# Causal attention and a chosen-expert linear layer, with layer norms and residuals

A Trainium2 kernel in raw Bass, and a series of changes to it. Each change is traced through the code, then its result is given.

The kernel walks `NU` units of 512 tokens. For each unit it normalises and projects the tokens, attends in four groups of four heads, and then applies the output projection and the chosen expert's linear layer. Every instruction is recorded by `put` in a list per engine, together with the semaphore tokens that it waits for, and `play` later issues each list in order. In `attend`, TensorE writes scores to `psS`, ScalarE writes their exponentials into three rotating `P` buffers, and TensorE multiplies these by `V` into `psO` and sums them into `psU`. Between those steps `fill` advances two generators that emit row maxima through `psM` and projections through `psW`, while `tick` releases work that was put off with `later`.

## The inputs

The reference program's inputs, by name, type and shape:

~~~text
L0_attn_x: float32 [4, 2048, 512]
L0_attn_Wq: float32 [512, 512]
L0_attn_bq: float32 [512]
L0_attn_Wk: float32 [512, 512]
L0_attn_bk: float32 [512]
L0_attn_Wv: float32 [512, 512]
L0_attn_bv: float32 [512]
L0_attn_Wp: float32 [512, 512]
L0_attn_bp: float32 [512]
L0_ffn_W: float32 [8, 512, 512]
L0_ffn_b: float32 [8, 512]
L0_ffn_logits: float32 [8]
L0_ffn_u: float32 [8]
~~~

## The kernel

This version passes the check below.

~~~python
import concourse.bass as bass
from concourse import mybir
from contextlib import ExitStack
def sandwich_block(nc, x, Wq, bq, Wk, bk, Wv, bv, Wp, bp, Wf, bf, logits, uni, cf, cb, out):
    F32 = mybir.dt.float32
    F16 = mybir.dt.float16
    BF16 = mybir.dt.bfloat16
    I32 = mybir.dt.int32
    U32 = mybir.dt.uint32
    ALU = mybir.AluOpType
    ACT = mybir.ActivationFunctionType
    AX = mybir.AxisListType
    RMAX = bass.bass_isa.ReduceOp.max
    NB, T, C = x.shape
    H, D = 16, 32
    NJ = T // 512
    NU = NB * NJ
    MW = 176
    T0 = (0, 168, 336)
    EPS = 1e-5
    XS = 256.0
    SM = float(2.0 ** 15)
    ctx = ExitStack()
    with ctx:
        def sb(name, shape, dt):
            return ctx.enter_context(nc.sbuf_tensor(name, shape, dt))
        WH = sb("WH", [128, 5, 4, 512], F16)
        WL = sb("WL", [128, 5, 4, 512], F16)
        KST = sb("KST", [128, H, 384 * NJ], F16)
        QST = sb("QST", [128, H, 512], F16)
        V = sb("V", [128, 3 * (NJ + 1), 512], F32)
        XB = sb("XB", [128, 4, 512], F32)
        XT = sb("XT", [128, 8, 512], F16)
        XTH, XTL = XT[:, 0:4, :], XT[:, 4:8, :]
        XP = sb("XP", [128, 2, 2, 512], F16)
        XC = sb("XC", [128, 8, 384], F16)
        XCH, XCL = XC[:, 0:4, :], XC[:, 4:8, :]
        QKH = sb("QKH", [128, 2, 512], F16)
        QKL = sb("QKL", [128, 2, 512], F16)
        SC = sb("SC", [128, 3, 512], F32)
        P = sb("P", [128, 3, 4, 512], F32)
        OTH = sb("OTH", [128, 4, 512], F16)
        OTL = sb("OTL", [128, 4, 512], F16)
        YX = sb("YX", [128, 4, 512], F32)
        XR = sb("XR", [128, 2, 512], F32)
        R3 = sb("R3", [128, 2, 512], BF16)
        ONB = sb("ONB", [128, 128], BF16)
        RC = sb("RC", [128, 2], F32)
        IDF = V[:, 13, 0:128]
        IDH = sb("IDH", [128, 128], F16)
        CB = sb("CB", [128, 128 + 96 + 3 * MW], BF16)
        ONES = sb("ONES", [128, 32], F32)
        MP = sb("MP", [128, NJ, 4, 4, 4], F32)
        MX = sb("MX", [128, 2, 4, 4], F32)
        MHL = sb("MHL", [128, 2, 4, 2, 4], F16)
        MROW = sb("MROW", [8, 2, 512], F16)
        STA = sb("STA", [128, 4, 4, 6], F32)
        MV = sb("MV", [128, 4, 4, 2], F32)
        RR = sb("RR", [128, 4, 3, 4], F32)
        NHALF = sb("NHALF", [128, 1], F32)
        BIA = sb("BIA", [128, 3, 4], F32)
        BIS = sb("BIS", [128, 2, 4], F32)
        WM = sb("WM", [128, 8], F32)
        WMA = sb("WMA", [128, 8], F32)
        PW = sb("PW", [128, 8], F32)
        BD = sb("BD", [128, 3], F32)
        SW = sb("SW", [128, 8], F32)
        SS = sb("SS", [128, 3], F32)
        CO = sb("CO", [128, 8], F32)
        EX = sb("EX", [128, 2], F32)
        G8 = XR[0:1, 0, 0:80].rearrange("p (k n) -> p k n", n=8)
        GI = XR[0:1, 1, 0:8].bitcast(U32)
        IDB = CB[:, 0:128]
        MASKM = CB[:, 128:224]
        MASKT = [CB[:, 224 + MW * i:224 + MW * (i + 1)] for i in range(3)]
        psS = ctx.enter_context(nc.psum_tensor("psS", [128, 2, 512], F32))
        psO = ctx.enter_context(nc.psum_tensor("psO", [128, 512], F32))
        psU = ctx.enter_context(nc.psum_tensor("psU", [128, 512], F32))
        psM = ctx.enter_context(nc.psum_tensor("psM", [128, 2, 512], F32))
        psW = ctx.enter_context(nc.psum_tensor("psW", [128, 2, 512], F32))
        sems, counts = {}, {}
        prog = {"pe": [], "act": [], "dve": [], "gp": [], "sp": []}
        def put(eng, fn, waits=(), sig=None):
            tok = None
            if sig:
                if sig not in sems:
                    sems[sig] = ctx.enter_context(nc.semaphore(sig))
                    counts[sig] = 0
                counts[sig] += 16 if eng == "sp" else 1
                tok = (sig, counts[sig])
            prog[eng].append((tuple(w for w in waits if w), fn, sig))
            return tok
        def play(eng, e):
            seen = {}
            for waits, fn, sig in prog[eng]:
                for s, v in waits:
                    if seen.get(s, 0) < v:
                        e.wait_ge(sems[s], v)
                        seen[s] = v
                i = fn(e)
                if sig:
                    i.then_inc(sems[sig], 16 if eng == "sp" else 1)
        def dma(o, i, waits=(), sig=None):
            return put("sp", lambda e: e.dma_start(o, i), waits, sig)
        def act(o, i, f, waits, sig, bias=0.0, scale=1.0):
            return put("act", lambda e: e.activation(o, i, f, bias=bias, scale=scale), waits, sig)
        def ts(eng, o, i, s1, s2, op0, op1, waits, sig):
            return put(eng, lambda e: e.tensor_scalar(o, i, s1, s2, op0, op1), waits, sig)
        def tt(eng, o, a, b, op, waits, sig):
            return put(eng, lambda e: e.tensor_tensor(o, a, b, op), waits, sig)
        def stt(o, a, s, b, op0, op1, waits, sig):
            return put("dve", lambda e: e.scalar_tensor_tensor(out=o, in0=a, scalar=s, in1=b, op0=op0, op1=op1),
                       waits, sig)
        def mm(o, l, r, start, stop, waits=(), sig=None):
            return put("pe", lambda e: e.matmul(o, l, r, start=start, stop=stop), waits, sig)
        def tr(o, i, ident, waits=(), sig=None):
            return put("pe", lambda e: e.transpose(o, i, ident), waits, sig)
        class St:
            pass
        st = St()
        st.w_free = [[], []]
        st.w_k = 0
        st.m_free = [[], [], []]
        st.m_at = 0
        st.sc_free = [[], []]
        st.sc_at = 0
        def load_x(u):
            b, j = divmod(u, NJ)
            st.x_in = [dma(XB[:, r, :], x[b, 512 * j + 128 * r:512 * j + 128 * r + 128, :], st.xb_free, f"d_x{r}")
                       for r in range(4)]
        st.xb_free = []
        load_x(0)
        dma(IDF, cf, sig="d_cf")
        dma(CB[:, :], cb, sig="d_cb")
        stage = [P[:, 0, :, :], P[:, 1, :, :], P[:, 2, :, :], V[:, 3:7, :], V[:, 7:11, :]]
        g8 = lambda k: G8[0:1, k, :]
        dl = dma(g8(0), logits[None, :], sig="d_lg")
        du = dma(g8(1), uni[None, :], sig="d_lu")
        dW = [dma(stage[n], w.rearrange("(k p) n -> p k n", p=128), sig=f"d_w{n}")
              for n, w in enumerate((Wq, Wk, Wv, Wp))]
        for n, b in enumerate((bq, bk)):
            for k in range(4):
                put("sp", lambda e, n=n, b=b, k=k: e.dma_start(
                    BIA[:, n, k:k + 1], b[128 * k:128 * k + 128].rearrange("(a d) -> d a", a=4),
                    allow_slow_non_contiguous=True), (), "d_b")
        db = put("sp", lambda e: e.dma_start(BIA[:, 2, :], bv.rearrange("(k p) -> p k", p=128),
                                             allow_slow_non_contiguous=True), (), "d_b")
        dbp = dma(V[:, 11, :], bp[None, :].broadcast_to([128, 512]), sig="d_bp")
        t = act(g8(2), g8(1), ACT.Ln, [du], "a_p")
        tln = act(g8(2), g8(2), ACT.Ln, [t], "a_p", scale=-1.0)
        t = put("dve", lambda e: e.max(g8(3), g8(0)), [dl], "v_p")
        t = ts("dve", g8(4), g8(0), G8[0:1, 3, 0:1], None, ALU.subtract, ALU.bypass, [t], "v_p")
        t = put("act", lambda e: e.activation(g8(5), g8(4), ACT.Exp, accum_out=G8[0:1, 6, 0:1]), [t], "a_p")
        t = act(G8[0:1, 6, 1:2], G8[0:1, 6, 0:1], ACT.Ln, [t], "a_p")
        t = ts("dve", g8(7), g8(4), G8[0:1, 6, 1:2], None, ALU.subtract, ALU.bypass, [t], "v_p")
        t = tt("dve", g8(7), g8(7), g8(2), ALU.subtract, [t, tln], "v_p")
        t = put("dve", lambda e: e.max(g8(8), g8(7)), [t], "v_p")
        t = put("dve", lambda e: e.max_index(GI[0:1, :], g8(8), g8(7)), [t], "v_p")
        pick = {}
        def load_expert(e):
            i = e.value_load(GI[0:1, 0:1], min_val=0, max_val=7)
            return e.dma_start(stage[4], Wf[bass.ds(i, 1), :, :].rearrange("a (k p) n -> p (a k) n", p=128))
        def load_expert_bias(e):
            i = e.value_load(GI[0:1, 0:1], min_val=0, max_val=7)
            return e.dma_start(V[:, 12, :], bf[bass.ds(i, 1), :].broadcast_to([128, 512]))
        dW.append(put("sp", load_expert, [t], "d_w4"))
        dbf = put("sp", load_expert_bias, [t], "d_bf")
        put("dve", lambda e: e.memset(ONES[:, :], 1.0), (), "v_c")
        idh = put("dve", lambda e: e.tensor_copy(IDH[:, :], IDF), [("d_cf", 16)], "v_c")
        put("dve", lambda e: e.memset(NHALF[:, :], -0.5), (), "v_c")
        put("dve", lambda e: e.memset(WM[:, :], 0.0), (), "v_c")
        put("dve", lambda e: e.memset(MP[:, :, :, :, :], -3.0e38), (), "v_c")
        put("dve", lambda e: e.memset(ONB[:, :], 1.0), (), "v_c")
        put("dve", lambda e: e.memset(R3[:, :, :], 0.0), (), "v_c")
        ready = put("dve", lambda e: e.memset(MX[:, :, :, :], 0.0), (), "v_c")
        one = lambda n: ONES[96:98, 0:1].rearrange("p (a n) -> p a n", a=1).broadcast_to([2, H, n])
        kconst = act(KST[96:98, :, 0:384], one(384), ACT.Copy, [ready], "a_k", scale=SM)
        st.xt_free = []
        st.xp_free = [[], []]
        st.xc_free = []
        st.qk_free = [[], []]
        st.qk_at = 0
        st.qst_free = [[], [], [], []]
        st.q_in = {}
        st.k_in = {}
        st.v_in = {}
        st.m_in = {}
        st.p_last, st.p_acc = 2, 0
        st.s_free = [None, None, None]
        st.s_at = 0
        st.o_free = []
        st.evac_free = []
        st.ot_free = []
        st.ot = {}
        st.yx_free = []
        st.xr_free = [[], []]
        st.mrow_free = [[], []]
        st.mhl_free = [None, None]
        st.mx_free = [None, None]
        st.m_count = 0
        st.pv_end = {}
        st.pend = None
        st.acc_tok = None
        st.later = []
        st.now = 0
        st.aged = {}
        GAP = 200
        KT = 650
        PROJ = 4 * KT
        TR = 700
        AGE = 3
        def moments(k, r, src, waits, scale):
            t = put("dve", lambda e: e.bn_stats(STA[:, k, r, :], src), waits, "v_ln")
            t = put("dve", lambda e: e.bn_aggr(MV[:, k, r, :], STA[:, k, r, :]), [t], "v_ln")
            ts("dve", RR[:, k, 2, r:r + 1], MV[:, k, r, 0:1], -1.0, None, ALU.mult, ALU.bypass, [t], "v_ln")
            t = ts("dve", RR[:, k, 0, r:r + 1], MV[:, k, r, 1:2], EPS, scale ** -2, ALU.add, ALU.mult, [t], "v_ln")
            return tt("gp", RR[:, k, 1, r:r + 1], RR[:, k, 0, r:r + 1], NHALF[:, :], ALU.pow, [t], "g_ln")
        def normed(k, r, o, i, waits):
            return ts("dve", o, i, RR[:, k, 2, r:r + 1], RR[:, k, 1, r:r + 1], ALU.add, ALU.mult, waits, "v_n")
        def later(n, fn):
            st.later.append((st.now + n, fn))
        def tick():
            st.now += 1
            due = [f for n, f in st.later if n <= st.now]
            st.later = [x for x in st.later if x[0] > st.now]
            for f in due:
                f()
        def until(cond):
            while not cond():
                yield None
        def transposed(r, tok):
            st.w_k ^= 1
            half = psW[:, st.w_k, :].bitcast(F16)
            for l in range(2):
                for kt in range(4):
                    tp = tr(half[:, 512 * l + 128 * kt:512 * l + 128 * kt + 128], XP[:, r % 2, l, 128 * kt:128 * kt + 128],
                            IDH[:, :], [idh, tok] + st.w_free[st.w_k], "p_w")
            st.xp_free[r % 2] = [tp]
            st.xt_in = act(XT[:, :, 128 * r:128 * r + 128], half.rearrange("p (k n) -> p k n", n=128), ACT.Copy,
                           [tp] + st.xt_free, "a_t")
            st.w_free[st.w_k] = [st.xt_in]
            yield TR, False
        class Turn:
            def __init__(self):
                self.n, self.sp = [None] * 4, [None] * 4
            def split(self, r):
                th = put("dve", lambda e: e.tensor_copy(XP[:, r % 2, 0, :], XB[:, r, :]),
                         [self.n[r]] + st.xp_free[r % 2], "v_n")
                later(1, lambda: self.low(r, th))
            def low(self, r, th):
                t = tt("gp", XP[:, r % 2, 1, :], XB[:, r, :], XP[:, r % 2, 0, :], ALU.subtract, [th], "g_p")
                st.xb_free = [t]
                self.sp[r] = (t, st.now + AGE)
            def early(self):
                for r in range(2):
                    yield from until(lambda: self.n[r])
                    self.split(r)
                yield 0, False
            def turned(self, after=lambda r: None):
                for r in range(4):
                    yield from until(lambda: self.sp[r] and st.now >= self.sp[r][1])
                    yield from transposed(r, self.sp[r][0])
                    after(r)
                    if r < 2:
                        yield from until(lambda: self.n[r + 2])
                        self.split(r + 2)
        def front(u):
            if u:
                load_x(u)
            st.turn1 = Turn()
            def first(r):
                t = moments(0, r, XB[:, r, :], [st.x_in[r], ready], XS)
                later(2, lambda: second(r, t))
            def second(r, t):
                st.turn1.n[r] = normed(0, r, XB[:, r, :], XB[:, r, :], [t])
            for r in range(4):
                later(2 * r + (8 if u else 1), lambda r=r: first(r))
            yield from st.turn1.early()
        def ln1():
            left = [0, 1, 2, 3]
            def gather(r):
                v4 = XT[:, :, 128 * r:128 * r + 128].rearrange("p k (g f) -> p k g f", f=4)[:, :, :, 0:3]
                v3 = XC[:, :, 96 * r:96 * r + 96].rearrange("p k (g f) -> p k g f", f=3)
                st.xc_in = act(v3, v4, ACT.Copy, [st.xt_in] + st.xc_free, "a_x")
                left.remove(r)
            yield from st.turn1.turned(lambda r: later(1, lambda: gather(r)))
            yield from until(lambda: not left)
            yield GAP, False
        def proj3(n, lh, ll, rh, rl, waits, bias=None):
            st.w_k ^= 1
            i = 0
            for kt in range(4):
                if kt:
                    yield KT * n // 512, True
                for l, r in ((lh, rh), (ll, rh), (lh, rl)):
                    end = i == 11 and bias is None
                    st.w_tok = mm(psW[:, st.w_k, 0:n], l(kt), r(kt), i == 0, end, list(waits) + st.w_free[st.w_k] if i == 0 else (),
                                  "p_w" if end else None)
                    i += 1
            if bias is not None:
                st.w_tok = mm(psW[:, st.w_k, 0:n], ONB[0:65, :], R3[0:65, bias, :], False, True, [fold], "p_w")
        def project_qk(u, mt, which):
            j = u % NJ
            n = 384 if which else 512
            c = slice(128 * mt, 128 * mt + 128)
            rh, rl = ((XCH, XCL) if which else (XTH, XTL))
            yield from proj3(n, lambda kt: WH[:, which, kt, c], lambda kt: WL[:, which, kt, c],
                             lambda kt: rh[:, kt, :], lambda kt: rl[:, kt, :], pe_ready + [st.xc_in, st.xt_in])
            tp = st.w_tok
            if which:
                st.xc_free = [tp]
            else:
                st.xt_free = [tp]
            i = st.qk_at % 2
            st.qk_at += 1
            ta = act(SC[:, 2, 0:n], psW[:, st.w_k, 0:n], ACT.Identity, [tp] + st.sc_free[0], "a_q",
                     bias=BIS[:, which, mt:mt + 1], scale=CO[:, which:which + 1])
            st.w_free[st.w_k] = [ta]
            yield KT * n // 512, False
            st.qk_done = False
            later(1, lambda: split_qk(u, mt, which, i, n, ta))
            yield from until(lambda: st.qk_done)
        def split_qk(u, mt, which, i, n, ta):
            j = u % NJ
            th = put("dve", lambda e: e.tensor_copy(QKH[:, i, 0:n], SC[:, 2, 0:n]), [ta] + st.qk_free[i], "v_q")
            tv = tt("gp", QKL[:, i, 0:n], SC[:, 2, 0:n], QKH[:, i, 0:n], ALU.subtract, [th], "g_q")
            st.sc_free[0] = [tv]
            st.qk_done = True
            rows = ((QKH, 0), (QKL, 32), (QKH, 64)) if which else ((QKH, 0), (QKH, 32), (QKL, 64))
            td = None
            for src, p0 in rows:
                dst = (KST[p0:p0 + 32, 4 * mt:4 * mt + 4, 384 * j:384 * j + 384] if which
                       else QST[p0:p0 + 32, 4 * mt:4 * mt + 4, :])
                td = dma(dst, src[:, i, 0:n], [tv] + st.qst_free[mt], f"d_{'qk'[which]}{mt}")
            st.qk_free[i] = [td]
            (st.k_in if which else st.q_in)[mt] = td
            st.aged[mt] = st.now + AGE
            if not which:
                st.at_qk = (u, mt)
        def project(u, mt):
            yield from project_qk(u, mt, 1)
            yield from project_qk(u, mt, 0)
        def project_qs(u):
            yield from project(u, 2)
            yield from project(u, 3)
        def project_v(u):
            vb = 3 * (u % (NJ + 1))
            for a in range(3):
                c = slice(128 * a, 128 * a + 128)
                yield from proj3(512, lambda kt: XCH[:, kt, c], lambda kt: XCL[:, kt, c],
                                 lambda kt: WH[:, 2, kt, :], lambda kt: WL[:, 2, kt, :], pe_ready + [st.xc_in])
                st.xc_free = [st.w_tok]
                tv = act(V[:, vb + a, :], psW[:, st.w_k, :], ACT.Copy, [st.w_tok, wv, st.pv_end.get(u - 2)] + ([fold] if u else []), "a_v",
                         scale=CO[:, 2:3])
                st.w_free[st.w_k] = [tv]
                st.v_in[u] = tv
                yield KT, False
        def chunks(w):
            out_, at = [], 0
            while w - at > 512:
                n = min(512, w - at - 96)
                out_.append((at, n))
                at += n
            out_.append((at, w - at))
            return out_
        def maxima_cost(u):
            j = u % NJ
            return 2 * GAP + 4 * sum(n // 2.4 for r in range(4) for _, n in chunks(384 * j + 96 * (r + 1)))
        def mslot():
            k = st.m_at % 2
            st.m_at += 1
            return k, st.m_free[k]
        def maxima(u, g):
            j = u % NJ
            tv = None
            yield from until(lambda: st.now >= st.aged[g])
            first = [st.q_in[g], st.k_in[g]] + pe_ready
            i = st.m_count % 2
            st.m_count += 1
            for r in range(4):
                for a in range(4):
                    h = 4 * g + a
                    cs = chunks(384 * j + 96 * (r + 1))
                    for ci, (c0, n) in enumerate(cs):
                        k, fr = mslot()
                        last = ci == len(cs) - 1
                        tp = mm(psM[:, k, 0:n], QST[0:96, h, 128 * r:128 * r + 128], KST[0:96, h, c0:c0 + n],
                                True, not last, first + fr, None if last else "p_m")
                        if last:
                            tp = mm(psM[:, k, n - 96:n], IDB, MASKM, False, True, (), "p_m")
                        tv = put("dve", lambda e, k=k, n=n, r=r, a=a, ci=ci: e.tensor_reduce(
                            MP[:, j, r, a, ci:ci + 1], psM[:, k, 0:n], AX.X, ALU.max), [tp, ready], "v_m")
                        st.m_free[k] = [tv]
                        yield n // 2.4, False
            tm = put("dve", lambda e: e.tensor_reduce(
                MX[:, i, :, :].rearrange("p r a -> p (r a)"), MP[:, j, :, :, :].rearrange("p r a c -> p (r a) c"),
                AX.X, ALU.max), [tv, st.mx_free[i]], "v_m")
            th = ts("dve", MHL[:, i, :, 0, :], MX[:, i, :, :], -1.0 / SM, None, ALU.mult, ALU.bypass,
                    [tm, st.mhl_free[i]], "v_m")
            tv = stt(MHL[:, i, :, 1, :], MX[:, i, :, :], -1.0 / SM, MHL[:, i, :, 0, :], ALU.mult, ALU.subtract,
                     [th], "v_m")
            st.mx_free[i] = tv
            yield GAP, False
            k, fr = mslot()
            half = psM[0:8, k, 0:256].bitcast(F16)
            for r in range(4):
                tp = tr(half[:, 128 * r:128 * r + 128], MHL[:, i, r, :, :].rearrange("p l a -> p (l a)"), IDH[:, :],
                        [tv] + fr, "p_m")
            st.mhl_free[i] = tp
            ta = act(MROW[:, i, :], half, ACT.Copy, [tp] + st.mrow_free[i], "a_m")
            st.m_free[k] = [ta]
            for l in range(2):
                td = dma(QST[96 + l:97 + l, 4 * g:4 * g + 4, :], MROW[4 * l:4 * l + 4, i, :],
                         [ta, ready] + st.qst_free[g], f"d_m{g}")
            st.mrow_free[i] = [td]
            st.m_in[g] = td
            yield 0, False
        def on_pe(j, sb_):
            return sb_ >= 3 * j or sb_ % 2 == 1
        def attend(u, g, fill):
            j = u % NJ
            nsb = 3 * j + 3
            rest = [i for i in range(3) if i != st.p_acc]
            acc = [i for i in rest if i != st.p_last][0]
            ring = [st.p_last, st.p_acc]
            st.p_acc = acc
            for sb_ in range(nsb):
                dg = sb_ - 3 * j
                t0 = T0[dg] if dg >= 0 else 0
                buf = acc if sb_ == 0 else ring[(sb_ - 1) % 2]
                st.p_last = buf
                te = added = None
                before = st.acc_tok
                for a in range(4):
                    k = st.s_at % 2
                    st.s_at += 1
                    h = 4 * g + a
                    tp = mm(psS[:, k, t0:512], KST[0:98, h, 128 * sb_:128 * sb_ + 128], QST[0:98, h, t0:512],
                            True, dg < 0, [st.q_in[g], st.k_in[g], st.m_in[g], st.s_free[k], kconst],
                            "p_qk" if dg < 0 else None)
                    if dg >= 0:
                        tp = mm(psS[:, k, t0:t0 + MW], IDB, MASKT[dg], False, True, (), "p_qk")
                    te = act(P[:, buf, a, t0:512], psS[:, k, t0:512], ACT.Exp, [tp] + st.p_free[buf], "a_e",
                             scale=EX[:, 1:2])
                    st.s_free[k] = te
                    if sb_ and not on_pe(j, sb_):
                        added = tt("gp", P[:, acc, a, :], P[:, acc, a, :], P[:, buf, a, :], ALU.add,
                                   [te, st.acc_pv, st.acc_te, before], "g_s")
                    fill()
                    if a == 1 and st.pend:
                        pv(st.pend)
                        fill()
                if added:
                    st.acc_tok = added
                st.qst_free[g] = [tp]
                if st.pend:
                    sums(st.pend, fill)
                st.pend = (u, g, sb_, t0, buf, acc, nsb, te, added)
        def rows_sum(buf, t0, start, stop, waits):
            for a in range(4):
                tp = mm(psU[32 * a:32 * a + 32, t0:512], ONES[:, :], P[:, buf, a, t0:512], start, stop, waits,
                        "p_u" if a == 3 else None)
            return tp
        def pv(item):
            u, g, sb_, t0, buf, acc, nsb, te, added = item
            j = u % NJ
            first, last = sb_ == 0, sb_ == nsb - 1
            vb = 3 * ((u - j + sb_ // 3) % (NJ + 1)) + sb_ % 3
            if first:
                st.u_on = False
                st.acc_tok = None
            tp = None
            for a in range(4):
                h = 4 * g + a
                tp = mm(psO[32 * a:32 * a + 32, t0:512], V[:, vb, 32 * h:32 * h + 32], P[:, buf, a, t0:512],
                        first, last, [te, st.v_in[u]] + (st.o_free if first else []), "p_pv" if a == 3 else None)
            if first:
                st.acc_pv = tp
                st.acc_te = te
            st.pv_tok = tp
        def sums(item, fill):
            u, g, sb_, t0, buf, acc, nsb, te, added = item
            j = u % NJ
            first, last = sb_ == 0, sb_ == nsb - 1
            tp = st.pv_tok
            st.p_free[buf] = [tp]
            if first and j:
                pass
            elif on_pe(j, sb_):
                if sb_ == 3 * j + 1 and j:
                    tu = rows_sum(acc, 0, not st.u_on, False, [st.acc_tok or st.acc_te] + st.o_free)
                    st.p_free[acc] = [tu]
                    st.u_on = True
                tu = rows_sum(buf, t0, not st.u_on, last, [te] + st.o_free)
                st.u_on = True
                st.p_free[buf] = [tu]
                st.u_tok = tu
                fill()
            else:
                st.p_free[buf] = [tp, added]
            if last:
                st.pv_end[u] = tp
                st.o_free = []
                evacuate(u, g, tp, st.u_tok)
        def evacuate(u, g, to, tu):
            t1 = act(SC[:, 0, :], psU[:, :], ACT.Copy, [tu] + st.evac_free, "a_o")
            t2 = act(SC[:, 1, :], psO[:, :], ACT.Copy, [to], "a_o", scale=SS[:, 2:3])
            st.o_free = [t2]
            def invert(i):
                c = slice(128 * i, 128 * i + 128)
                t = put("dve", lambda e: e.reciprocal(SC[:, 0, c], SC[:, 0, c]), [t1], "v_o")
                later(1, lambda: invert(i + 1) if i < 3 else scale(t))
            def scale(t):
                t = tt("gp", SC[:, 1, :], SC[:, 1, :], SC[:, 0, :], ALU.mult, [t, t2], "g_o")
                later(1, lambda: high(t))
            def high(t):
                t = act(OTH[:, g, :], SC[:, 1, :], ACT.Copy, [t] + st.ot_free, "a_o")
                later(1, lambda: low(t))
            def low(t):
                t = tt("gp", OTL[:, g, :], SC[:, 1, :], OTH[:, g, :], ALU.subtract, [t], "g_o")
                st.evac_free = [t]
                st.ot[u, g] = t
            later(2, lambda: invert(0))
        def finish_a(u):
            b, j = divmod(u, NJ)
            yield from until(lambda: (u, 3) in st.ot)
            age = st.now + AGE
            yield from until(lambda: st.now >= age)
            xrow = lambda r: x[b, 512 * j + 128 * r:512 * j + 128 * r + 128, :]
            xr = [dma(XR[:, r, :], xrow(r), st.xr_free[r], f"d_r{r}") for r in range(2)] + [None, None]
            st.turn2 = Turn()
            xb_free = st.xb_free
            def zeroth(r, t):
                t = moments(1, r, YX[:, r, :], [t], 1.0)
                later(2, lambda: first(r, t))
            def first(r, t):
                t = normed(1, r, YX[:, r, :], YX[:, r, :], [t])
                t = tt("gp", YX[:, r, :], YX[:, r, :], XR[:, r % 2, :], ALU.add, [t, xr[r]], "g_r")
                st.xr_free[r % 2] = [t]
                if r < 2:
                    xr[r + 2] = dma(XR[:, r, :], xrow(r + 2), [t], f"d_r{r}")
                later(3, lambda: second(r, t))
            def second(r, t):
                t = moments(2, r, YX[:, r, :], [t], XS)
                later(2, lambda: third(r, t))
            def third(r, t):
                st.turn2.n[r] = normed(2, r, XB[:, r, :], YX[:, r, :], [t] + xb_free)
            for r in range(4):
                c = slice(128 * r, 128 * r + 128)
                yield from proj3(512, lambda kt: OTH[:, kt, c], lambda kt: OTL[:, kt, c],
                                 lambda kt: WH[:, 3, kt, :], lambda kt: WL[:, 3, kt, :], [st.ot[u, 3]], 0)
                st.ot_free = [st.w_tok]
                tv = act(YX[:, r, :], psW[:, st.w_k, :], ACT.Copy, [st.w_tok] + st.yx_free, "a_y", scale=CO[:, 3:4])
                st.w_free[st.w_k] = [tv]
                later(1, lambda r=r, tv=tv: zeroth(r, tv))
                yield KT, False
        def finish_t():
            yield from st.turn2.early()
            yield from st.turn2.turned()
        def finish_b(u):
            b, j = divmod(u, NJ)
            done = []
            def start(r, t):
                t = moments(3, r, XR[:, r % 2, :], [t], 1.0)
                later(2, lambda: rest(r, t))
            def rest(r, t):
                t = normed(3, r, XR[:, r % 2, :], XR[:, r % 2, :], [t])
                t = tt("gp", XR[:, r % 2, :], XR[:, r % 2, :], YX[:, r, :], ALU.add, [t], "g_r")
                st.yx_free = [t]
                st.xr_free[r % 2] = [dma(out[b, 512 * j + 128 * r:512 * j + 128 * r + 128, :], XR[:, r % 2, :], [t], f"d_o{r % 2}")]
                done.append(r)
            for r in range(4):
                c = slice(128 * r, 128 * r + 128)
                yield from until(lambda: len(done) >= r - 1)
                yield from proj3(512, lambda kt: XTH[:, kt, c], lambda kt: XTL[:, kt, c],
                                 lambda kt: WH[:, 4, kt, :], lambda kt: WL[:, 4, kt, :], [st.xt_in], 1)
                st.xt_free = [st.w_tok]
                tv = act(XR[:, r % 2, :], psW[:, st.w_k, :], ACT.Copy, [st.w_tok] + st.xr_free[r % 2], "a_y", scale=CO[:, 4:5])
                st.w_free[st.w_k] = [tv]
                later(1, lambda r=r, tv=tv: start(r, tv))
                yield KT, False
            yield from until(lambda: len(done) == 4)
        def drain(it):
            for _ in it:
                tick()
        def chain(*its):
            for it in its:
                yield from it
        def merge(*its):
            its, idle = list(its), 0
            while its:
                it = its.pop(0)
                hold = True
                while hold:
                    try:
                        r = next(it)
                    except StopIteration:
                        break
                    if r is None:
                        its.append(it)
                        idle += 1
                        if idle >= len(its):
                            yield None
                            idle = 0
                        break
                    idle = 0
                    hold = r[1]
                    if not hold:
                        its.append(it)
                    yield r
        class Filler:
            def __init__(self, it, cost, points, start=0.0, end=1.0):
                self.it = it
                self.at, self.begin, self.spent = 0, start * points, 0
                self.rate, self.owed = cost / max((end - start) * points, 1), 0.0
            def turn(self):
                self.at += 1
                self.idle = False
                if self.at > self.begin:
                    self.owed = min(self.owed + self.rate, 3 * self.rate + KT)
            def step(self):
                if self.it is None or self.idle or self.owed <= 0:
                    return False
                try:
                    r = next(self.it)
                    if r is None:
                        self.idle = True
                    else:
                        self.owed -= r[0]
                        self.spent += r[0]
                except StopIteration:
                    self.it = None
                return True
            def rest(self, need):
                while self.it is not None and not need():
                    self.owed = 1
                    self.idle = False
                    self.step()
                    tick()
        QK = KT * 3 + PROJ
        drain(front(0))
        drain(ln1())
        def pow2(o, i, waits):
            return ts("dve", o.bitcast(I32), i.bitcast(I32), 0x7F800000, None, ALU.bitwise_and, ALU.bypass,
                      waits, "v_p")
        def largest(ns, c):
            for n in ns:
                t = put("dve", lambda e, n=n: e.tensor_reduce(WM[:, n:n + 1], stage[n].rearrange("p k n -> p (k n)"),
                                                              AX.X, ALU.max, apply_absolute_value=True),
                        [dW[n], ready], "v_p")
            if ns[0] == 0:
                for n in range(3):
                    t = put("dve", lambda e, n=n: e.tensor_reduce(WM[:, 5 + n:6 + n], BIA[:, n, :], AX.X, ALU.max,
                                                                  apply_absolute_value=True), [db, ready], "v_p")
            t = put("gp", lambda e: e.partition_all_reduce(WMA[:, :], WM[:, :], 128, RMAX), [t], "g_c")
            t = ts("dve", WMA[:, :], WMA[:, :], 1e-18, None, ALU.max, ALU.bypass, [t], "v_p")
            t = pow2(PW[:, c], WMA[:, c], [t])
            t = put("dve", lambda e: e.reciprocal(SW[:, c], PW[:, c]), [t], "v_p")
            t = ts("dve", SW[:, c], SW[:, c], 2.0 ** 14, None, ALU.mult, ALU.bypass, [t], "v_p")
            return ts("dve", CO[:, c], PW[:, c], 2.0 ** -14, None, ALU.mult, ALU.bypass, [t], "v_p")
        def split_weights(n, t):
            wh, wl, w = WH[:, n, :, :], WL[:, n, :, :], stage[n]
            if n < 2:
                for k, m in [(k, m) for k in range(4) for m in range(4)]:
                    c = slice(128 * m, 128 * m + 128)
                    o = lambda t: t[:, k, c].rearrange("p (d a) -> p a d", a=4)
                    i = w[:, k, c].rearrange("p (a d) -> p a d", a=4)
                    w1 = act(o(wh), i, ACT.Copy, [t], "a_w", scale=SW[:, n:n + 1])
                    r = stt(o(wl), i, SW[:, n:n + 1], o(wh), ALU.mult, ALU.subtract, [w1], "v_w")
                return r
            f = lambda t: t.rearrange("p k n -> p (k n)")
            w1 = act(f(wh), f(w), ACT.Copy, [t], "a_w", scale=SW[:, n:n + 1])
            return stt(f(wl), f(w), SW[:, n:n + 1], f(wh), ALU.mult, ALU.subtract, [w1], "v_w")
        t = tsw = largest((0, 1, 2), slice(0, 3))
        t = stt(BD[:, :], WMA[:, 0:3], float(C), WMA[:, 5:8], ALU.mult, ALU.add, [t], "v_p")
        t = pow2(BD[:, :], BD[:, :], [t])
        t = put("dve", lambda e: e.reciprocal(SS[:, :], BD[:, :]), [t], "v_p")
        t0 = ts("dve", SS[:, 0:2], SS[:, 0:2], 2.0 ** 11, None, ALU.mult, ALU.bypass, [t], "v_p")
        t = ts("dve", SS[:, 2:3], SS[:, 2:3], 2.0 ** 14, None, ALU.mult, ALU.bypass, [t0], "v_p")
        t = ts("dve", CO[:, 5:8], CO[:, 0:3], 1.0 / XS, None, ALU.mult, ALU.bypass, [t], "v_p")
        t = tt("dve", CO[:, 0:2], CO[:, 5:7], SS[:, 0:2], ALU.mult, [t], "v_p")
        t = ts("dve", CO[:, 2:3], CO[:, 7:8], 1.0, None, ALU.mult, ALU.bypass, [t], "v_p")
        t = put("dve", lambda e: e.reciprocal(CO[:, 5:6], SS[:, 2:3]), [t], "v_p")
        for n in range(2):
            t = ts("dve", BIS[:, n, :], BIA[:, n, :], SS[:, n:n + 1], None, ALU.mult, ALU.bypass, [t], "v_p")
        t = tt("dve", EX[:, 0:1], SS[:, 0:1], SS[:, 1:2], ALU.mult, [t], "v_p")
        t = put("dve", lambda e: e.reciprocal(EX[:, 1:2], EX[:, 0:1]), [t], "v_p")
        tsc = ts("dve", EX[:, 1:2], EX[:, 1:2], float(D) ** -0.5, None, ALU.mult, ALU.bypass, [t], "v_p")
        split_weights(1, tsw)
        wqk = split_weights(0, tsw)
        pe_ready = [("d_cf", 16), ("d_cb", 16), ready, kconst, idh, wqk, tsc]
        drain(project(0, 0))
        wv = split_weights(2, tsw)
        st.p_free = [[wv], [wv], [wv]]
        drain(maxima(0, 0))
        drain(project_v(0))
        drain(project(0, 1))
        kconst = act(KST[96:98, :, 384:], one(384 * NJ - 384), ACT.Copy, [ready], "a_k", scale=SM)
        t = largest((3, 4), slice(3, 5))
        t = ts("dve", CO[:, 4:5], CO[:, 4:5], 1.0 / XS, None, ALU.mult, ALU.bypass, [t], "v_p")
        tsc = tt("dve", CO[:, 3:4], CO[:, 3:4], CO[:, 5:6], ALU.mult, [t], "v_p")
        split_weights(3, tsc)
        split_weights(4, tsc)
        rounded = V[0:65, 14, 0:256].bitcast(BF16)
        bvb = V[:, 13, :].rearrange("p (k n) -> p k n", k=4)
        t = put("dve", lambda e: e.tensor_copy(bvb, BIA[:, 2, :].rearrange("p (k o) -> p k o", o=1).broadcast_to([128, 4, 128])),
                [db, idh], "v_f")
        st.w_k ^= 1
        for kt in range(4):
            tp = mm(psW[:, st.w_k, :], bvb[:, kt, :], stage[3][:, kt, :], kt == 0, kt == 3, [t, dW[3]] + st.w_free[st.w_k], "p_w")
        t = tt("dve", V[:, 11, :], V[:, 11, :], psW[:, st.w_k, :], ALU.add, [tp, dbp], "v_f")
        st.w_free[st.w_k] = [t]
        trc = put("dve", lambda e: e.reciprocal(RC[:, :], CO[:, 3:5]), [tsc], "v_f")
        for n, (b_, tb) in enumerate(((V[0:65, 11, :], t), (V[0:65, 12, :], dbf))):
            t1 = ts("dve", b_, b_, RC[0:65, n:n + 1], None, ALU.mult, ALU.bypass, [tb, trc], "v_f")
            for row in (0, 32, 64):
                tf = put("dve", lambda e, b_=b_, n=n, row=row: e.tensor_copy(R3[row:row + 1, n, :], b_[row:row + 1, :]),
                         [t1, ready], "v_f")
                if row < 64:
                    t2 = put("dve", lambda e, b_=b_: e.tensor_copy(rounded, b_), [t1, tf], "v_f")
                    t1 = tt("dve", b_, b_, rounded, ALU.subtract, [t2], "v_f")
        fold = tf
        slow, cost = [], 0
        for u in range(NU):
            j = u % NJ
            nsb = 3 * j + 3
            more = u + 1 < NU
            for g in range(4):
                need = lambda: True
                if g == 0:
                    slow.append(merge(project_qs(u), finish_a(u - 1)) if u else project_qs(u))
                    cost += 2 * QK + (4 * PROJ if u else 0)
                    need = lambda: st.at_qk == (u, 3)
                if g == 1:
                    if u:
                        slow.append(chain(finish_t(), merge(finish_b(u - 1), front(u + 1)) if more else finish_b(u - 1)))
                        cost += 4 * PROJ + 4 * TR
                    else:
                        slow.append(front(u + 1))
                if g == 2 and more:
                    slow += [ln1(), project(u + 1, 0)]
                    cost += 4 * TR + QK
                    need = lambda: st.at_qk == (u + 1, 0)
                if g == 3 and more:
                    slow += [project_v(u + 1), project(u + 1, 1)]
                    cost += 3 * PROJ + QK
                    need = lambda: st.at_qk == (u + 1, 1)
                fu, fg = (u, g + 1) if g < 3 else (u + 1, 0)
                n = 5 * nsb
                a = Filler(maxima(fu, fg) if fu < NU else None, maxima_cost(fu) if fu < NU else 0, n, 0.05, 0.95)
                b = Filler(chain(*slow), cost, n, 0.0, 0.9)
                def fill():
                    tick()
                    a.turn()
                    b.turn()
                    while a.step() | b.step():
                        pass
                attend(u, g, fill)
                a.rest(lambda: False)
                b.rest(need)
                cost = max(cost - b.spent, 0)
                slow = [b.it] if b.it is not None else []
        pv(st.pend)
        sums(st.pend, lambda: None)
        while st.later:
            tick()
        drain(chain(*slow))
        drain(finish_a(NU - 1))
        drain(finish_t())
        drain(finish_b(NU - 1))
        last = [(s, counts[s]) for s in counts if s.startswith("d_")]
        block = ctx.enter_context(nc.Block())
        @block.sync
        def _(e):
            play("sp", e)
            for s, v in last:
                e.wait_ge(sems[s], v)
        @block.gpsimd
        def _(e):
            play("gp", e)
        @block.scalar
        def _(e):
            play("act", e)
        @block.vector
        def _(e):
            play("dve", e)
        @block.tensor
        def _(e):
            play("pe", e)
_INS = ['L0_attn_x', 'L0_attn_Wq', 'L0_attn_bq', 'L0_attn_Wk', 'L0_attn_bk', 'L0_attn_Wv', 'L0_attn_bv',
        'L0_attn_Wp', 'L0_attn_bp', 'L0_ffn_W', 'L0_ffn_b', 'L0_ffn_logits', 'L0_ffn_u']
def kernel(**inputs):
    import numpy as _np
    import ml_dtypes as _ml
    import concourse.bacc as _bacc
    from concourse import mybir as _mybir
    from concourse.bass_utils import run_bass_kernel_spmd as _run
    nc = _bacc.Bacc("TRN2", target_bir_lowering=False, num_devices=1, dynamic_dma_scratch_size=1024)
    arrays, args = {}, []
    def give(name, a):
        arrays[f"in_{name}_dram"] = a
        args.append(nc.dram_tensor(f"in_{name}_dram", a.shape, _mybir.dt.from_np(a.dtype), kind="ExternalInput").ap())
    for name in _INS:
        give(name, _np.ascontiguousarray(inputs[name]))
    BIG = -1.0e38
    cb = _np.zeros((128, 128 + 96 + 3 * 176), _np.float32)
    cb[:, 0:128] = _np.eye(128)
    key = _np.arange(384)
    tok = 4 * (key // 3) + key % 3
    cb[:, 128:224] = _np.where(tok[None, 0:96] > _np.arange(128)[:, None], BIG, 0.0)
    for i, t0 in enumerate((0, 168, 336)):
        cb[:, 224 + 176 * i:224 + 176 * (i + 1)] = _np.where(
            tok[128 * i:128 * i + 128, None] > t0 + _np.arange(176)[None, :], BIG, 0.0)
    give("cf", _np.eye(128, dtype=_np.float32))
    give("cb", cb.astype(_ml.bfloat16))
    shape = inputs['L0_attn_x'].shape
    args.append(nc.dram_tensor("out_0_dram", shape, _mybir.dt.float32, kind="ExternalOutput").ap())
    sandwich_block(nc, *args)
    r = _run(nc, [arrays], core_ids=[0])
    return r.results[0]["out_0_dram"]
~~~

## The check

Each version is built for the chip and then run in the instruction-level simulator with its race detector on. The run must end, and the outputs must be finite and agree with the reference within bounds. A version can fail by a data race (a PSUM bank conflict among them), a semaphore race, a deadlock, NaN or inf, wrong values, a read of memory that it has not written, or a refusal by the build. The simulator fills memory that was never written with NaN and refuses most reads of bytes that still belong to an earlier tile.

## Change 1, to the kernel above

~~~diff
--- before.py
+++ after.py
@@ -76,8 +76,8 @@
         psS = ctx.enter_context(nc.psum_tensor("psS", [128, 2, 512], F32))
         psO = ctx.enter_context(nc.psum_tensor("psO", [128, 512], F32))
         psU = ctx.enter_context(nc.psum_tensor("psU", [128, 512], F32))
-        psM = ctx.enter_context(nc.psum_tensor("psM", [128, 2, 512], F32))
-        psW = ctx.enter_context(nc.psum_tensor("psW", [128, 2, 512], F32))
+        psM = ctx.enter_context(nc.psum_tensor("psM", [128, 3, 512], F32))
+        psW = ctx.enter_context(nc.psum_tensor("psW", [128, 512], F32))
         sems, counts = {}, {}
         prog = {"pe": [], "act": [], "dve": [], "gp": [], "sp": []}
         def put(eng, fn, waits=(), sig=None):
@@ -229,16 +229,15 @@
             while not cond():
                 yield None
         def transposed(r, tok):
-            st.w_k ^= 1
-            half = psW[:, st.w_k, :].bitcast(F16)
+            half = psW[:, :].bitcast(F16)
             for l in range(2):
                 for kt in range(4):
                     tp = tr(half[:, 512 * l + 128 * kt:512 * l + 128 * kt + 128], XP[:, r % 2, l, 128 * kt:128 * kt + 128],
-                            IDH[:, :], [idh, tok] + st.w_free[st.w_k], "p_w")
+                            IDH[:, :], [idh, tok] + st.w_free, "p_w")
             st.xp_free[r % 2] = [tp]
             st.xt_in = act(XT[:, :, 128 * r:128 * r + 128], half.rearrange("p (k n) -> p k n", n=128), ACT.Copy,
                            [tp] + st.xt_free, "a_t")
-            st.w_free[st.w_k] = [st.xt_in]
+            st.w_free = [st.xt_in]
             yield TR, False
         class Turn:
             def __init__(self):
@@ -287,18 +286,17 @@
             yield from until(lambda: not left)
             yield GAP, False
         def proj3(n, lh, ll, rh, rl, waits, bias=None):
-            st.w_k ^= 1
             i = 0
             for kt in range(4):
                 if kt:
                     yield KT * n // 512, True
                 for l, r in ((lh, rh), (ll, rh), (lh, rl)):
                     end = i == 11 and bias is None
-                    st.w_tok = mm(psW[:, st.w_k, 0:n], l(kt), r(kt), i == 0, end, list(waits) + st.w_free[st.w_k] if i == 0 else (),
+                    st.w_tok = mm(psW[:, 0:n], l(kt), r(kt), i == 0, end, list(waits) + st.w_free if i == 0 else (),
                                   "p_w" if end else None)
                     i += 1
             if bias is not None:
-                st.w_tok = mm(psW[:, st.w_k, 0:n], ONB[0:65, :], R3[0:65, bias, :], False, True, [fold], "p_w")
+                st.w_tok = mm(psW[:, 0:n], ONB[0:65, :], R3[0:65, bias, :], False, True, [fold], "p_w")
         def project_qk(u, mt, which):
             j = u % NJ
             n = 384 if which else 512
@@ -313,9 +311,9 @@
                 st.xt_free = [tp]
             i = st.qk_at % 2
             st.qk_at += 1
-            ta = act(SC[:, 2, 0:n], psW[:, st.w_k, 0:n], ACT.Identity, [tp] + st.sc_free[0], "a_q",
+            ta = act(SC[:, 2, 0:n], psW[:, 0:n], ACT.Identity, [tp] + st.sc_free[0], "a_q",
                      bias=BIS[:, which, mt:mt + 1], scale=CO[:, which:which + 1])
-            st.w_free[st.w_k] = [ta]
+            st.w_free = [ta]
             yield KT * n // 512, False
             st.qk_done = False
             later(1, lambda: split_qk(u, mt, which, i, n, ta))
@@ -350,9 +348,9 @@
                 yield from proj3(512, lambda kt: XCH[:, kt, c], lambda kt: XCL[:, kt, c],
                                  lambda kt: WH[:, 2, kt, :], lambda kt: WL[:, 2, kt, :], pe_ready + [st.xc_in])
                 st.xc_free = [st.w_tok]
-                tv = act(V[:, vb + a, :], psW[:, st.w_k, :], ACT.Copy, [st.w_tok, wv, st.pv_end.get(u - 2)] + ([fold] if u else []), "a_v",
+                tv = act(V[:, vb + a, :], psW[:, :], ACT.Copy, [st.w_tok, wv, st.pv_end.get(u - 2)] + ([fold] if u else []), "a_v",
                          scale=CO[:, 2:3])
-                st.w_free[st.w_k] = [tv]
+                st.w_free = [tv]
                 st.v_in[u] = tv
                 yield KT, False
         def chunks(w):
@@ -367,7 +365,7 @@
             j = u % NJ
             return 2 * GAP + 4 * sum(n // 2.4 for r in range(4) for _, n in chunks(384 * j + 96 * (r + 1)))
         def mslot():
-            k = st.m_at % 2
+            k = st.m_at % 3
             st.m_at += 1
             return k, st.m_free[k]
         def maxima(u, g):
@@ -550,8 +548,8 @@
                 yield from proj3(512, lambda kt: OTH[:, kt, c], lambda kt: OTL[:, kt, c],
                                  lambda kt: WH[:, 3, kt, :], lambda kt: WL[:, 3, kt, :], [st.ot[u, 3]], 0)
                 st.ot_free = [st.w_tok]
-                tv = act(YX[:, r, :], psW[:, st.w_k, :], ACT.Copy, [st.w_tok] + st.yx_free, "a_y", scale=CO[:, 3:4])
-                st.w_free[st.w_k] = [tv]
+                tv = act(YX[:, r, :], psW[:, :], ACT.Copy, [st.w_tok] + st.yx_free, "a_y", scale=CO[:, 3:4])
+                st.w_free = [tv]
                 later(1, lambda r=r, tv=tv: zeroth(r, tv))
                 yield KT, False
         def finish_t():
@@ -575,8 +573,8 @@
                 yield from proj3(512, lambda kt: XTH[:, kt, c], lambda kt: XTL[:, kt, c],
                                  lambda kt: WH[:, 4, kt, :], lambda kt: WL[:, 4, kt, :], [st.xt_in], 1)
                 st.xt_free = [st.w_tok]
-                tv = act(XR[:, r % 2, :], psW[:, st.w_k, :], ACT.Copy, [st.w_tok] + st.xr_free[r % 2], "a_y", scale=CO[:, 4:5])
-                st.w_free[st.w_k] = [tv]
+                tv = act(XR[:, r % 2, :], psW[:, :], ACT.Copy, [st.w_tok] + st.xr_free[r % 2], "a_y", scale=CO[:, 4:5])
+                st.w_free = [tv]
                 later(1, lambda r=r, tv=tv: start(r, tv))
                 yield KT, False
             yield from until(lambda: len(done) == 4)
@@ -705,11 +703,10 @@
         bvb = V[:, 13, :].rearrange("p (k n) -> p k n", k=4)
         t = put("dve", lambda e: e.tensor_copy(bvb, BIA[:, 2, :].rearrange("p (k o) -> p k o", o=1).broadcast_to([128, 4, 128])),
                 [db, idh], "v_f")
-        st.w_k ^= 1
         for kt in range(4):
-            tp = mm(psW[:, st.w_k, :], bvb[:, kt, :], stage[3][:, kt, :], kt == 0, kt == 3, [t, dW[3]] + st.w_free[st.w_k], "p_w")
-        t = tt("dve", V[:, 11, :], V[:, 11, :], psW[:, st.w_k, :], ALU.add, [tp, dbp], "v_f")
-        st.w_free[st.w_k] = [t]
+            tp = mm(psW[:, :], bvb[:, kt, :], stage[3][:, kt, :], kt == 0, kt == 3, [t, dW[3]] + st.w_free, "p_w")
+        t = tt("dve", V[:, 11, :], V[:, 11, :], psW[:, :], ALU.add, [tp, dbp], "v_f")
+        st.w_free = [t]
         trc = put("dve", lambda e: e.reciprocal(RC[:, :], CO[:, 3:5]), [tsc], "v_f")
         for n, (b_, tb) in enumerate(((V[0:65, 11, :], t), (V[0:65, 12, :], dbf))):
             t1 = ts("dve", b_, b_, RC[0:65, n:n + 1], None, ALU.mult, ALU.bypass, [tb, trc], "v_f")
~~~

The change gives `psM` a third bank for `maxima`, reduces `psW` to one bank, and replaces the per-bank `st.w_free` lists by one list while their initial values stay. Two things are to be checked: whether every writer of `psW` waits for the previous group's reader without splitting an open accumulation group, and whether the initial `st.w_free` and three-entry `st.m_free` give `put` valid waits.

`proj3` puts `st.w_free` on the first matmul of a group; `transposed` and the bias fold put it on all of theirs. Each user then emits one reader, an `act` or the fold's `tt`, and stores its token in `st.w_free` before it next yields. The three yields inside `proj3` carry `True`, which `merge` takes as `hold = r[1]` and resumes the same generator; `chain` and `drain` never switch. The other filler, `maxima`, writes no PSUM tensor but `psM`, and no `later` callback emits a matmul. So one group at a time occupies the bank, and it opens after its predecessor was read.

`put` keeps `tuple(w for w in waits if w)`. The initial `[[], []]` adds two empty lists, both falsy and both dropped; the first reader replaces the value by a list of one token. `st.m_free` has three lists, so `st.m_at % 3` always finds one, and each slot's reduce or copy stores its token there. The PSUM tensors take 2 + 1 + 1 + 3 + 1 = 8 banks.

Verdict: it passes the check.

Result: the version passed the check.

## Change 2, on top of change 1

~~~diff
--- before.py
+++ after.py
@@ -118,8 +118,7 @@
         class St:
             pass
         st = St()
-        st.w_free = [[], []]
-        st.w_k = 0
+        st.w_free = []
         st.m_free = [[], [], []]
         st.m_at = 0
         st.sc_free = [[], []]
@@ -208,7 +207,7 @@
         KT = 650
         PROJ = 4 * KT
         TR = 700
-        AGE = 3
+        AGE = 5
         def moments(k, r, src, waits, scale):
             t = put("dve", lambda e: e.bn_stats(STA[:, k, r, :], src), waits, "v_ln")
             t = put("dve", lambda e: e.bn_aggr(MV[:, k, r, :], STA[:, k, r, :]), [t], "v_ln")
~~~

The change initializes `st.w_free` as one empty list, drops `st.w_k`, and raises `AGE` from 3 to 5 ticks. Two things are to be checked: whether every generator held by `until` on an age still receives the ticks that release it, and whether work delayed by the larger `AGE` is still emitted before `attend` and later stages use its tokens and buffers.

Ages are compared with `st.now`, which only `tick` advances. `fill` ticks and then calls both `turn` methods, which clear `idle` and add to `owed`; `rest` ticks after each `step`, `drain` after each item. The bound is fixed when set, so five ticks release any generator held on an age. No line reads `st.w_k`, and `[]` adds no wait.

`a.rest(lambda: False)` exhausts the next group's `maxima`, so `st.m_in` precedes its `attend`. `b.rest(need)` stops at `st.at_qk`, and `project_v` stands before `project(u + 1, 1)` in the chain.

`finish_a` has no such need, yet must read `OTH` before `high` of the next unit's group 0 overwrites it. With the fewest blocks, `nsb` = 3, `evacuate` runs at fill 6, `low` at 14, and the age ends at 19. That `attend` has 18 fills, so `finish_a` starts by fill 1 of group 1. Its 16 steps of 650, at 1,748 a fill, are out by fill 6; `high` comes at fill 13. Longer units start it inside group 0.

Verdict: it passes the check.

Result: the version passed the check.

## Change 3, on top of change 2

~~~diff
--- before.py
+++ after.py
@@ -444,21 +444,18 @@
                         added = tt("gp", P[:, acc, a, :], P[:, acc, a, :], P[:, buf, a, :], ALU.add,
                                    [te, st.acc_pv, st.acc_te, before], "g_s")
                     fill()
-                    if a == 1 and st.pend:
-                        pv(st.pend)
-                        fill()
                 if added:
                     st.acc_tok = added
                 st.qst_free[g] = [tp]
                 if st.pend:
-                    sums(st.pend, fill)
+                    pv(st.pend, fill)
                 st.pend = (u, g, sb_, t0, buf, acc, nsb, te, added)
         def rows_sum(buf, t0, start, stop, waits):
             for a in range(4):
                 tp = mm(psU[32 * a:32 * a + 32, t0:512], ONES[:, :], P[:, buf, a, t0:512], start, stop, waits,
                         "p_u" if a == 3 else None)
             return tp
-        def pv(item):
+        def pv(item, fill):
             u, g, sb_, t0, buf, acc, nsb, te, added = item
             j = u % NJ
             first, last = sb_ == 0, sb_ == nsb - 1
@@ -474,12 +471,7 @@
             if first:
                 st.acc_pv = tp
                 st.acc_te = te
-            st.pv_tok = tp
-        def sums(item, fill):
-            u, g, sb_, t0, buf, acc, nsb, te, added = item
-            j = u % NJ
-            first, last = sb_ == 0, sb_ == nsb - 1
-            tp = st.pv_tok
+            fill()
             st.p_free[buf] = [tp]
             if first and j:
                 pass
@@ -692,7 +684,6 @@
         drain(maxima(0, 0))
         drain(project_v(0))
         drain(project(0, 1))
-        kconst = act(KST[96:98, :, 384:], one(384 * NJ - 384), ACT.Copy, [ready], "a_k", scale=SM)
         t = largest((3, 4), slice(3, 5))
         t = ts("dve", CO[:, 4:5], CO[:, 4:5], 1.0 / XS, None, ALU.mult, ALU.bypass, [t], "v_p")
         tsc = tt("dve", CO[:, 3:4], CO[:, 3:4], CO[:, 5:6], ALU.mult, [t], "v_p")
@@ -756,8 +747,7 @@
                 b.rest(need)
                 cost = max(cost - b.spent, 0)
                 slow = [b.it] if b.it is not None else []
-        pv(st.pend)
-        sums(st.pend, lambda: None)
+        pv(st.pend, lambda: None)
         while st.later:
             tick()
         drain(chain(*slow))
~~~

The change joins `sums` to `pv`, called after each block's four heads, and removes the second `kconst` activation on `KST[96:98, :, 384:]`. Two things are to be checked: whether `st.p_free` covers every reader of a `P` buffer before its next exponential, and whether rows 96 and 97 of `KST` are written for every key column that the matmuls in `attend` read.

The `P` ring returns to a buffer after two blocks. `pv` for block `sb_ - 2` runs at the end of block `sb_ - 1` and stores its token in `st.p_free`, with `added` where GpSimd reads the buffer, or the later `p_u` token in its place. The exponential of block `sb_` is emitted after that and waits for it, so the first place holds.

Rows 0 to 95 of `KST` come from the DMAs in `split_qk`, whose `p0` is 0, 32 or 64, each 32 rows deep. Rows 96 and 97 have one writer left, the `act` on `KST[96:98, :, 0:384]`. The tensor has `384 * NJ` columns, and the use of `V[0:65, 14, 0:256]` needs `3 * (NJ + 1)` to be at least 15, so `NJ` is at least 4.

Unit 0 has `nsb` = 3 and reads columns 0 to 383, all written. Unit 1 has `j` = 1 and `nsb` = 6. At `sb_` = 3 its score matmul takes `KST[0:98, h, 128 * sb_:128 * sb_ + 128]`, columns 384 to 511, including rows 96 and 97. No instruction has written those bytes, so the matmul reads uninitialised memory.

Verdict: it reads memory that it has not written, or goes out of bounds.

Result: the version read memory that it had not written, or went out of bounds.

~~~text
RuntimeError: Attempt to read data for sbuf tensor KST (id: 8) accessed memory that's partially uninitialized
~~~
